# A change to a kernel

A Trainium2 kernel in Tile for eight cores. Each change is traced through the code before it is run; then its result is given, and at the end why.

## The reference

~~~python
import numpy as np
import jax
import jax.numpy as jnp
def _softmax(x, axis=-1):
    return jax.nn.softmax(x, axis=axis)
def _gelu(x):
    return jax.nn.gelu(x, approximate=True)
def _silu(x):
    return jax.nn.silu(x)
def _sigmoid(x):
    return jax.nn.sigmoid(x)
def _layernorm(x, axis=-1, eps=1e-05):
    m = jnp.mean(x, axis=axis, keepdims=True)
    v = jnp.var(x, axis=axis, keepdims=True)
    return (x - m) / jnp.sqrt(v + eps)
def _scatter_add(tgt, idx, src, axis=0):
    return tgt.at[idx].add(src)
def _segment_sum(src, seg, n):
    return jax.ops.segment_sum(src, seg, n)
kernel_name = 'mk_cond_resid_d1_seqx_r4_d7d879'
def setup_float32(seed: int=0):
    np.random.seed(seed)
    _w = jnp.asarray
    def _rec_inputs():
        import jax
        import jax.numpy as jnp
        _rk = jax.random.key(0)
        x = -0.0005207 + 1.001 * jax.random.normal(jax.random.fold_in(_rk, 1), (16, 256, 256), jnp.float32)
        _lenS = 256 - jax.random.randint(jax.random.fold_in(_rk, 7), (16,), 0, max(1, 256 // 4) + 1, jnp.int32)
        _lenS2 = 256 - jax.random.randint(jax.random.fold_in(_rk, 8), (16,), 0, max(1, 256 // 4) + 1, jnp.int32)
        fside_Bx8_0 = jax.random.uniform(jax.random.fold_in(_rk, 11), (16, 8), jnp.float32, 0.0, 0.556406)
        condB_sharedgateprob = jax.random.uniform(jax.random.fold_in(_rk, 12), (16,), jnp.float32, 0.0, 0.794948)
        return (x, fside_Bx8_0, condB_sharedgateprob)
    x, fside_Bx8_0, condB_sharedgateprob = _rec_inputs()
    def _L0_cond_setup():
        import jax, jax.numpy as jnp
        import numpy as np
        E, B, S, D, F = (8, 2, 256, 256, 1024)
        key = jax.random.key(0)
        ks = jax.random.split(key, 9)
        sc_d = 1.0 / np.sqrt(D)
        sc_f = 1.0 / np.sqrt(F)
        hidden_states = jax.random.normal(ks[0], (B, S, D), dtype=jnp.float32)
        gating_probs = jax.nn.softmax(jax.random.normal(ks[1], (B, E), dtype=jnp.float32), axis=-1)
        shared_gate_prob = jax.nn.sigmoid(jax.random.normal(ks[2], (B, 1), dtype=jnp.float32))
        Wg = jax.random.normal(ks[3], (E, D, F), dtype=jnp.float32) * sc_d
        Wu = jax.random.normal(ks[4], (E, D, F), dtype=jnp.float32) * sc_d
        Wd = jax.random.normal(ks[5], (E, F, D), dtype=jnp.float32) * sc_f
        Sg = jax.random.normal(ks[6], (D, F), dtype=jnp.float32) * sc_d
        Su = jax.random.normal(ks[7], (D, F), dtype=jnp.float32) * sc_d
        Sd = jax.random.normal(ks[8], (F, D), dtype=jnp.float32) * sc_f
        return {'hidden_states': hidden_states, 'gating_probs': gating_probs, 'shared_gate_prob': shared_gate_prob, 'Wg': Wg, 'Wu': Wu, 'Wd': Wd, 'Sg': Sg, 'Su': Su, 'Sd': Sd}
    _L0_cond_all = _L0_cond_setup()
    _L0_cond_in = {k: v for k, v in _L0_cond_all.items() if k in ('Wg', 'Wu', 'Wd', 'Sg', 'Su', 'Sd')}
    del _L0_cond_all
    return {'x': x, 'fside_Bx8_0': fside_Bx8_0, 'condB_sharedgateprob': condB_sharedgateprob, 'L0_cond_Wg': _L0_cond_in['Wg'], 'L0_cond_Wu': _L0_cond_in['Wu'], 'L0_cond_Wd': _L0_cond_in['Wd'], 'L0_cond_Sg': _L0_cond_in['Sg'], 'L0_cond_Su': _L0_cond_in['Su'], 'L0_cond_Sd': _L0_cond_in['Sd']}
def reference_float32(x, fside_Bx8_0, condB_sharedgateprob, L0_cond_Wg, L0_cond_Wu, L0_cond_Wd, L0_cond_Sg, L0_cond_Su, L0_cond_Sd):
    import jax
    import jax.numpy as jnp
    def _L0_cond_ref(hidden_states, gating_probs, shared_gate_prob, Wg, Wu, Wd, Sg, Su, Sd):
        import jax, jax.numpy as jnp
        import numpy as np
        E, B, S, D, F = (8, 2, 256, 256, 1024)
        h = hidden_states
        g = jnp.einsum('bsd,edf->ebsf', h, Wg)
        u = jnp.einsum('bsd,edf->ebsf', h, Wu)
        expert_outs = jnp.einsum('ebsf,efd->ebsd', jax.nn.silu(g) * u, Wd)
        expert_output = jnp.einsum('be,ebsd->bsd', gating_probs, expert_outs)
        shared = jnp.einsum('bsf,fd->bsd', jax.nn.silu(h @ Sg) * (h @ Su), Sd)
        sg = shared_gate_prob[:, :, None]
        return (1.0 - sg) * expert_output + sg * shared
    x = x + _L0_cond_ref(x, fside_Bx8_0, condB_sharedgateprob[:, None], L0_cond_Wg, L0_cond_Wu, L0_cond_Wd, L0_cond_Sg, L0_cond_Su, L0_cond_Sd)
    return x
_drawn_inputs = setup_float32
def setup_float32(seed=0):
    import zlib
    import numpy as np
    out = dict(_drawn_inputs(seed))
    spreads = {}
    factors = {}
    for name, (base, spread) in spreads.items():
        noise = np.random.default_rng([zlib.crc32(name.encode()), seed]).standard_normal(out[name].shape)
        drawn = base * np.exp(spread * noise) if base else spread * noise
        out[name] = jnp.asarray(drawn.astype(out[name].dtype))
    for name, factor in factors.items():
        out[name] = (out[name] * factor).astype(out[name].dtype)
    return out
def setup_inputs():
    return {k: jnp.asarray(v).astype(jnp.bfloat16) for k, v in setup_float32(0).items()}
def reference(**inputs):
    out = reference_float32(**{k: v.astype(jnp.float32) for k, v in inputs.items()})
    return jax.tree.map(lambda v: v.astype(jnp.bfloat16), out)
~~~

## The kernel

This version passes the check below.

~~~python
from contextlib import ExitStack
from concourse import mybir, masks
from concourse.libnrt import PhysicalAddress, logical_to_physical_core_id
from concourse.kernels.custom_comms.operand import get_peer_info
BF = mybir.dt.bfloat16
F32 = mybir.dt.float32
ACT = mybir.ActivationFunctionType
ALU = mybir.AluOpType
ENG = mybir.EngineType
E, F, D = 9, 1024, 256
GROUPS = [list(range(8))]
QUARTERS = [slice(d, d + 64) for d in (0, 128, 64, 192)]
LAG = (5, 6)
TOKENS = (256, 192, 64)
TAIL = 24
LEAD = 1
def input_shard_spec():
    s = ("core_a", "core_b", "hbm")
    return {"x": (s, None, None), "fside_Bx8_0": (s, None), "condB_sharedgateprob": (s,)}
def gather_to_rank0(tc, cc, pieces, waits):
    for arm in tc.SwitchCoreId([ENG.Pool, ENG.SP]):
        node = arm.pa.node_id
        base = arm.logical - arm.logical % 8
        r = arm.logical - base
        pa0 = PhysicalAddress.from_phys(logical_to_physical_core_id(base, node), node_id=node)
        if r:
            peer = get_peer_info(arm.pa, pa0)
            for sem, _, parts, _ in pieces:
                for src, dst in parts:
                    cc.remote_dma(dst(r), src, remote_sem=sem, local_sem=sem, pid=pa0.pnc,
                                  routing_id=pa0.rid, dma_engine_mask=peer.peer_dma_mask)
            for sem, _, parts, _ in pieces:
                cc.wait_inc(sem, bin(peer.peer_dma_mask).count("1") * len(parts),
                            acquire_for_writing=[src for src, _ in parts], block_collective=True)
        else:
            total = 0
            for k in range(1, 8):
                pk = PhysicalAddress.from_phys(logical_to_physical_core_id(base + k, node), node_id=node)
                total += bin(get_peer_info(pk, pa0).peer_dma_mask).count("1")
            for k, piece in enumerate(pieces):
                piece[3](True)
                if k == 0:
                    cc.wait_entry_barrier(synchronizes=[p[1] for p in pieces])
                for sem, sent in waits:
                    if sent[-1] is piece:
                        cc.wait_inc(sem, total * sum(len(p[2]) for p in sent), acquire=[p[1] for p in sent])
                        for p in sent:
                            p[3](False)
def kernel(tc, ins, outs):
    nc = tc.nc
    out = outs[0].rearrange("b s d -> (b s) d").rearrange("(r n) d -> n r d", r=8)
    xrows = ins["x"].rearrange("b s d -> (b s) d")
    x = ins["x"].rearrange("b s d -> (b s) d").rearrange("(q p) d -> p q d", p=128)
    Wg, Wu, Wd = ins["L0_cond_Wg"], ins["L0_cond_Wu"], ins["L0_cond_Wd"]
    Sg, Su, Sd = ins["L0_cond_Sg"], ins["L0_cond_Su"], ins["L0_cond_Sd"]
    with ExitStack() as ctx:
        const = ctx.enter_context(tc.sbuf_pool(name="const", bufs=1))
        work = ctx.enter_context(tc.sbuf_pool(name="work", bufs=5))
        pairs = ctx.enter_context(tc.sbuf_pool(name="pairs", bufs=3))
        keep = ctx.enter_context(tc.sbuf_pool(name="keep", bufs=1))
        pg = ctx.enter_context(tc.psum_pool(name="pg", bufs=3))
        pu = ctx.enter_context(tc.psum_pool(name="pu", bufs=3))
        pacc = ctx.enter_context(tc.psum_pool(name="pacc", bufs=2))
        xs = const.tile([128, 2, D], BF, name="xs")
        wg = [const.tile([128, 2, F], BF, name=f"wg{e}") for e in range(E)]
        wu = [const.tile([128, 2, F], BF, name=f"wu{e}") for e in range(E)]
        wd = [const.tile([128, 8, D], BF, name=f"wd{e}") for e in range(E)]
        gsrc = [(Wg[e] if e < 8 else Sg).rearrange("(c p) f -> p c f", p=128) for e in range(E)]
        usrc = [(Wu[e] if e < 8 else Su).rearrange("(c p) f -> p c f", p=128) for e in range(E)]
        dsrc = [(Wd[e] if e < 8 else Sd).rearrange("(c p) f -> p c f", p=128) for e in range(E)]
        gp = const.tile([128, 2, 8], BF, name="gp")
        sg = const.tile([128, 2], BF, name="sg")
        ident = const.tile([128, 128], BF, name="ident")
        warm = const.tile([128, 128], BF, name="warm")
        xq0 = const.tile([128, D], BF, name="xq0")
        xq1 = const.tile([128, 128], BF, name="xq1")
        every = [const.tile([128, 7, 2, D], BF, name=f"every{p}") for p in range(2)]
        every_q = [const.tile([32, 7, D], BF, name=f"every_q{i}") for i in range(2)]
        arrivals = (*every_q[::-1], *every[::-1])
        def load_gu(e, lo, hi):
            f = slice(lo * 128, hi * 128)
            nc.sync.dma_start(out=wg[e][:, :, f], in_=gsrc[e][:, :, f])
            nc.sync.dma_start(out=wu[e][:, :, f], in_=usrc[e][:, :, f])
        def load_d(e, lo, hi):
            nc.sync.dma_start(out=wd[e][:, lo:hi], in_=dsrc[e][:, lo:hi])
        xT = const.tile([128, 2, 2, 128], BF, name="xT")
        xT2 = const.tile([128, 2, 256], BF, name="xT2")
        with tc.manual_schedule(engines={ENG.SP, ENG.Pool, ENG.Activation}):
            nc.gpsimd.dma_start(out=gp[:].rearrange("p b e -> p (b e)"),
                                in_=ins["fside_Bx8_0"].rearrange("b e -> (b e)").partition_broadcast(128))
            nc.gpsimd.dma_start(out=sg[:], in_=ins["condB_sharedgateprob"][:].partition_broadcast(128))
            masks.make_identity(nc, ident[:])
            nc.sync.dma_start(out=xs[:, 0], in_=x[:, 0])
            load_gu(0, 0, 2)
            nc.sync.dma_start_transpose(out=xT[:, 1], in_=xrows[128:256])
            nc.vector.memset(warm[:], 0.0)
            nc.vector.memset(xq0[96:128], 0.0)
            nc.scalar.activation(out=wg[0][:, 0, 256:257], in_=warm[:, 0:1], func=ACT.Silu)
            nc.scalar.dma_start(out=wg[0][:, :, 256:512], in_=gsrc[0][:, :, 256:512])
            nc.scalar.dma_start(out=wu[0][:, :, 256:512], in_=usrc[0][:, :, 256:512])
            load_gu(0, 4, 6)
            load_gu(0, 6, 8)
            load_gu(1, 0, 2)
            load_d(0, 0, 4)
            load_gu(1, 2, 4)
            load_gu(1, 4, 6)
            load_d(0, 4, 8)
            load_gu(1, 6, 8)
            for e in range(2, 4):
                for c in range(0, 8, 4):
                    load_gu(e, c, c + 4)
                    load_d(e - 1, c, c + 4)
            for e in range(4, E + 1):
                for c in range(0, 8, 4 if e == 8 else 8):
                    if e < E:
                        load_gu(e, c, c + (4 if e == 8 else 8))
                for c in range(0, 8, 4):
                    load_d(e - 1, c, c + 4)
                if e == 6:
                    for q in range(2):
                        nc.sync.dma_start_transpose(out=xT2[:, :, q * 128:q * 128 + 128],
                                                    in_=xrows[256 + q * 128:384 + q * 128])
                    for q in range(1, 2):
                        nc.sync.dma_start(out=xs[:, q], in_=x[:, q])
                    nc.sync.dma_start(out=xq0[64:96], in_=xrows[448:480])
                    for dh in range(2):
                        nc.sync.dma_start(out=xq1[64 + dh * 32:96 + dh * 32],
                                          in_=xrows[480:512, dh * 128:(dh + 1) * 128])
        coef = const.tile([128, 2, E], F32, name="coef")
        om = const.tile([128, 2], F32, name="om")
        hsum, wsum, hpair = {}, {}, {}
        h2 = keep.tile([128, 8 * E, TOKENS[2]], BF, name="h2")
        sm = const.tile([128, 7, 128], F32, name="sm")
        r = [const.tile([128, 128], F32, name=f"r{i}") for i in range(4)]
        def sum_weights(w, v, eng):
            eng.tensor_add(out=w[:, :, 0:2], in0=v[:, :, :, 0:128], in1=v[:, :, :, 128:256])
            eng.tensor_sub(out=w[:, :, 2:4].rearrange("p i a d -> p i (a d)"), in0=v[:, :, 0], in1=v[:, :, 1])
            eng.tensor_add(out=w[:, :, 4], in0=v[:, :, 0, 0:128], in1=v[:, :, 1, 128:256])
        def sum_weights_half(n):
            w = pairs.tile([128, 2, 5, 128], BF, name="wsum", bufs=5)
            e, c = divmod(n % 18 * 4, 8)
            sum_weights(w, wd[e][:, c:c + 4].rearrange("p (i j) d -> p i j d", j=2),
                        nc.gpsimd if n in (19, 21, 27, 29, 31, 33, 35) else nc.vector)
            wsum[n] = w
        def sum_hidden_half(n):
            t = pairs.tile([128, 2, 5, 128], BF, name="hsum", bufs=5)
            h, m = hpair[n], TOKENS[n // 18] // 2
            nc.vector.tensor_add(out=t[:, :, 0:2, 0:m], in0=h[:, :, 0].rearrange("p i (a d) -> p i a d", a=2),
                                 in1=h[:, :, 1].rearrange("p i (a d) -> p i a d", a=2))
            nc.vector.tensor_sub(out=t[:, :, 2:4, 0:m], in0=h[:, :, :, m:2 * m], in1=h[:, :, :, 0:m])
            nc.vector.tensor_add(out=t[:, :, 4, 0:m], in0=h[:, :, 0, 0:m], in1=h[:, :, 1, m:2 * m])
            hsum[n] = t
        def down_products(p, k):
            n, i = divmod(p * 36 + k, 2)
            e, c = divmod(k * 2, 8)
            m = TOKENS[p] // 2
            h, t, w = hpair[n][:, i], hsum[n][:, i, :, 0:m], wsum[n][:, i]
            ha, hb = h[:, 0, 0:m], h[:, 1, m:2 * m]
            ba, bb = wd[e][:, c, 0:128], wd[e][:, c + 1, 128:256]
            if k == 0:
                m_acc[p] = [pacc.tile([128, 4, 128], F32, name=f"m{p}{i}", tag="acc") for i in range(2)]
            for m1, (a, b) in enumerate(((t[:, 4], w[:, 4]), (hb, w[:, 2]), (t[:, 0], bb), (t[:, 3], w[:, 1]),
                                         (t[:, 1], ba), (ha, w[:, 3]), (t[:, 2], w[:, 0]))):
                dst = m_acc[p][m1 // 4][:, m1 % 4]
                if p:
                    dst, a, b = dst[:, 0:m], b, a
                nc.tensor.matmul(dst, a, b, start=k == 0 and m1 % 4 == 0, stop=k == 35, skip_group_check=True)
        m_acc = {}
        def take_products(p):
            m = 128 if p == 0 else TOKENS[p] // 2
            for i in range(2):
                n = 4 - i
                nc.scalar.copy(out=sm[:, 4 * i:4 * i + n, 0:m], in_=m_acc[p][i][:, 0:n, 0:m])
        def combine_products(p, xb, yb):
            m = 128 if p == 0 else TOKENS[p] // 2
            m1, n4, m5, n7, m2, m3, m6 = [sm[:, i, 0:m] for i in range(7)]
            c11, c12, c21, c22 = [t[:, 0:m] for t in r]
            v = nc.vector
            w = nc.gpsimd if p else v
            yield lambda: v.tensor_sub(out=c11, in0=m1, in1=n4)
            yield lambda: w.tensor_add(out=c12, in0=m3, in1=m5)
            yield lambda: w.tensor_sub(out=c21, in0=m2, in1=n4)
            yield lambda: w.tensor_sub(out=c22, in0=m1, in1=m2)
            yield lambda: v.tensor_sub(out=c11, in0=c11, in1=m5)
            yield lambda: w.tensor_add(out=c22, in0=c22, in1=m3)
            yield lambda: w.tensor_add(out=yb(1, 0), in0=c21, in1=xb(1, 0))
            yield lambda: w.tensor_add(out=yb(0, 1), in0=c12, in1=xb(0, 1))
            yield lambda: v.tensor_sub(out=c11, in0=c11, in1=n7)
            yield lambda: w.tensor_add(out=c22, in0=c22, in1=m6)
            yield lambda: v.tensor_add(out=yb(0, 0), in0=c11, in1=xb(0, 0))
            yield lambda: w.tensor_add(out=yb(1, 1), in0=c22, in1=xb(1, 1))
        items = [(p, e, c0) for p in range(2) for e in range(E) for c0 in range(0, 8, 2)]
        items += [(2, e, c0) for e in range(E) for c0 in range(0, 8, 4)]
        b = [(2, e, c0) for e in range(E) for c0 in range(0, 8, 2)]
        state = {}
        def project(dst, w, it, q=None):
            p, e, c0 = it
            xt = (lambda k: xT[:, :, k], lambda k: xT2[:, k, 0:192], lambda k: xT2[:, k, 192:256])[p]
            if it == (0, 0, 0):
                for k in range(2):
                    for j in range(2):
                        nc.tensor.matmul(dst[:, j, q * 128:(q + 1) * 128], w[:, k, j * 128:(j + 1) * 128],
                                         xT[:, q, k], start=j + k + q == 0, stop=k == 1, skip_group_check=True)
                return
            for j in range(dst.shape[1]):
                for k in range(2):
                    nc.tensor.matmul(dst[:, j, :], w[:, k, (c0 + j) * 128:(c0 + j + 1) * 128],
                                     xt(k), start=k == 0, stop=k == 1)
        def gate_up(it):
            p, e, c0 = it
            n = TOKENS[p]
            g = pg.tile([128, 2, 256], F32, name="g")[:].rearrange("p j t -> p (j t)")
            u = pu.tile([128, 2, 256], F32, name="u")[:].rearrange("p j t -> p (j t)")
            s = work.tile([128, 2, 256], BF, name="s")[:].rearrange("p j t -> p (j t)")
            v = work.tile([128, 2, 256], BF, name="v")[:].rearrange("p j t -> p (j t)")
            g, u, s, v = [t[:, 0:(4 if p == 2 else 2) * n].rearrange("p (j t) -> p j t", t=n) for t in (g, u, s, v)]
            if it == (0, 0, 0):
                for q in range(2):
                    project(g, wg[e], it, q)
                    project(u, wu[e], it, q)
            else:
                project(g, wg[e], it)
            nc.scalar.activation(out=s, in_=g, func=ACT.Silu)
            if it != (0, 0, 0):
                project(u, wu[e], it)
            if p == 2:
                h = h2[:, e * 8 + c0:e * 8 + c0 + 4]
                nc.vector.scalar_tensor_tensor(out=h, in0=u, scalar=coef[:, 1, e:e + 1], in1=s,
                                               op0=ALU.mult, op1=ALU.mult)
                for c in range(0, 4, 2):
                    state[p, e, c0 + c] = h[:, c:c + 2]
            else:
                k, i = divmod(p * 36 + c0 // 2 + e * 4, 2)
                if i == 0:
                    hpair[k] = pairs.tile([128, 2, 2, 256], BF, name="hpair", bufs=5)[:, :, :, 0:n]
                h = hpair[k][:, i]
                nc.scalar.activation(out=v, in_=u, func=ACT.Copy, scale=coef[:, p, e:e + 1])
                nc.vector.tensor_mul(out=h, in0=s, in1=v)
                if i:
                    sum_hidden_half(k)
                    sum_weights_half(k)
                state[it] = h
        def down_by_fours(pair, acc, t):
            for i, it in enumerate(pair):
                p, e, c0 = it
                h = state[it]
                for j in range(2):
                    o = i * 64 + j * 32
                    nc.tensor.matmul(acc[o:o + 32, :], h[:, j, t:t + 32], wd[e][:, c0 + j, :],
                                     start=e == 0 and c0 < 4, stop=e == E - 1 and c0 >= 4, skip_group_check=True)
        def down_last_quarter(lo, hi, late, t):
            chunks = [(it, j) for it in b for j in range(2)]
            first, rest = chunks[:-TAIL], chunks[-TAIL:]
            n = len(first) // 2 - LEAD
            work = []
            for g in range(4):
                rows = slice(g * 32, (g + 1) * 32)
                dh = slice(g % 2 * 128, (g % 2 + 1) * 128)
                side = first[:n] if g < 2 else first[n:]
                work.append([((lo, hi)[g // 2][rows, :], c, dh, i == 0, i == len(side) - 1) for i, c in enumerate(side)]
                            + [(late[g // 2][rows, :], c, QUARTERS[g], i == 0, i == TAIL - 1)
                               for i, c in enumerate(rest)])
            busy = [0] * 4
            while any(work):
                g = min((g for g in range(4) if work[g]), key=lambda g: (busy[g], g))
                dst, ((p, e, c0), j), d, start, stop = work[g].pop(0)
                nc.tensor.matmul(dst, state[p, e, c0][:, j, t:t + 32], wd[e][:, c0 + j, d], start=start, stop=stop,
                                 skip_group_check=True)
                busy[g] += d.stop - d.start
        y = const.tile([128, 2, D], BF, name="y")
        yT = const.tile([128, 2, TOKENS[1]], BF, name="yT")
        y1 = const.tile([128, 2, D], BF, name="y1")
        def finish(cc, p, ys):
            ev = every[p]
            blocks = [(q, slice(0, min(128, TOKENS[p] - q * 128))) for q in range(2)]
            def store(own):
                for q, o in blocks:
                    rows = out[p * 256 + q * 128:p * 256 + q * 128 + o.stop]
                    if own:
                        nc.sync.dma_start(out=rows[:, 0], in_=ys[o, q])
                    else:
                        nc.sync.dma_start(out=rows[:, 1:8], in_=ev[o, :, q])
            if p == 0:
                parts = [(ys.rearrange("p q d -> p (q d)"), lambda r: ev[:, r - 1].rearrange("p q d -> p (q d)"))]
            else:
                parts = [(ys[o, q], lambda r, q=q, o=o: ev[o, r - 1, q]) for q, o in blocks]
            return cc.sems[p], ev[:].rearrange("p r q d -> p r (q d)"), parts, store
        def finish_third_quarter(cc, acc):
            part = const.tile([64, D], F32, name="part_q0")
            sums = [const.tile([32, D], F32, name=f"sum_q0{i}") for i in range(2)]
            yq = const.tile([32, D], BF, name="yq0")
            ev, rows = every_q[0], out[448:480]
            nc.vector.tensor_add(out=part[:], in0=acc[64:128], in1=xq0[64:128])
            for i in range(2):
                o = slice(i * 32, (i + 1) * 32)
                nc.vector.tensor_add(out=sums[i][:], in0=acc[o], in1=part[o])
            nc.vector.tensor_add(out=yq[:], in0=sums[0][:], in1=sums[1][:])
            def store(own):
                if own:
                    nc.gpsimd.dma_start(out=rows[:, 0], in_=yq[:])
                else:
                    nc.sync.dma_start(out=rows[:, 1:8], in_=ev[:])
            return cc.sems[2], ev[:], [(yq[:], lambda r: ev[:, r - 1])], store
        def fold_last_quarter(lo, hi):
            part = const.tile([64, 128], F32, name="part_q1")
            early = const.tile([128, 64], F32, name="early_q1")
            for c in range(0, 128, 64):
                nc.vector.tensor_add(out=part[:, c:c + 64], in0=hi[64:128, c:c + 64], in1=xq1[64:128, c:c + 64])
            for i in range(2):
                d = slice(i * 64, (i + 1) * 64)
                nc.vector.tensor_add(out=early[d], in0=lo[0:64, d], in1=part[:, d])
            return early
        def finish_last_quarter(cc, late, early):
            yq = const.tile([128, 64], BF, name="yq1")
            ev, rows = every_q[1], out[480:512]
            for i in range(2):
                rs = slice(i * 64, (i + 1) * 64)
                nc.vector.tensor_add(out=yq[rs], in0=late[i][rs], in1=early[rs])
            parts = [(yq[k * 32:(k + 1) * 32], d) for k, d in enumerate(QUARTERS)]
            own = const.tile([32, D], BF, name="own_q1")
            for src, d in parts:
                nc.vector.tensor_copy(out=own[:, d], in_=src)
            def store(mine):
                if mine:
                    nc.gpsimd.dma_start(out=rows[:, 0], in_=own[:])
                else:
                    nc.sync.dma_start(out=rows[:, 1:8], in_=ev[:])
            return cc.sems[3], ev[:], [(src, lambda r, d=d: ev[:, r - 1, d]) for src, d in parts], store
        with tc.manual_schedule(engines={ENG.PE, ENG.DVE, ENG.Activation}):
            dummy = pu.tile([128, 512], F32, name="dummy", tag="u")
            def warmup(n):
                for _ in range(n):
                    nc.tensor.matmul(dummy[:, 0:128], warm[:], warm[:], start=True, stop=True)
            warmup(17)
            for c in range(2):
                pt = pg.tile([128, 128], BF, name=f"pt{c}", tag="g")
                nc.tensor.transpose(pt[:], xs[:, 0, c * 128:(c + 1) * 128], ident[:])
                nc.vector.tensor_copy(out=xT[:, 0, c], in_=pt[:])
            warmup(3)
            nc.vector.tensor_scalar(out=om[:], in0=sg[:], scalar1=-1.0, scalar2=1.0, op0=ALU.mult, op1=ALU.add)
            for blk in range(2):
                nc.vector.tensor_scalar(out=coef[:, blk, 0:8], in0=gp[:, blk, :], scalar1=om[:, blk:blk + 1],
                                        scalar2=None, op0=ALU.mult)
            nc.vector.tensor_copy(out=coef[:, :, 8], in_=sg[:])
            combine = [combine_products(0, lambda t, d: xs[:, t, d * 128:(d + 1) * 128],
                                        lambda t, d: y[:, t, d * 128:(d + 1) * 128]),
                       combine_products(1, lambda t, d: xT2[:, d, t * 96:(t + 1) * 96],
                                        lambda t, d: yT[:, d, t * 96:(t + 1) * 96])]
            for i, it in enumerate(items):
                gate_up(it)
                if it == (0, 7, 0):
                    for t in arrivals:
                        head = t[0:1].rearrange("p r q d -> p (r q d)") if len(t.shape) == 4 else \
                            t[0:1].rearrange("p r d -> p (r d)")
                        nc.gpsimd.tensor_copy(out=head[:, 0:1], in_=state[0, 7, 0][0:1, 0, 0:1])
                    cc = ctx.enter_context(tc.collective(replica_groups=GROUPS, sems=4,
                                                         shared_outs=[t[:] for t in arrivals]))
                for p in range(2):
                    k = i - LAG[p] - 36 * p
                    if 0 <= k < 36:
                        down_products(p, k)
                    if k == 35:
                        take_products(p)
                    if k > 35:
                        for _ in range(2):
                            for step in combine[p]:
                                step()
                                break
                if i == 46:
                    first = finish(cc, 0, y[:])
                    gather_to_rank0(tc, cc, [first], [(first[0], [first])])
                if i == 60:
                    nc.tensor.addr_align(256, offset=250)
            pt = pg.tile([128, 2, D], BF, name="y1t", tag="g")
            for d in range(2):
                for t in range(0, TOKENS[1], 32):
                    o = t % 128
                    nc.tensor.transpose(pt[o:o + 32, t // 128, d * 128:(d + 1) * 128], yT[:, d, t:t + 32], ident[:])
            for q in range(2):
                o = slice(0, min(128, TOKENS[1] - q * 128))
                nc.scalar.copy(out=y1[o, q], in_=pt[o, q])
            second = finish(cc, 1, y1[:])
            gather_to_rank0(tc, cc, [second], [(second[0], [second])])
            acc = pacc.tile([128, D], F32, name="acc_q0", tag="acc")
            for i in range(0, 36, 2):
                down_by_fours(b[i:i + 2], acc, 0)
            third = finish_third_quarter(cc, acc)
            lo, hi = [pg.tile([128, 128], F32, name=f"acc_q1{n}", tag="g") for n in ("lo", "hi")]
            late = [pu.tile([128, 64], F32, name=f"acc_q1{n}", tag="u") for n in range(2)]
            down_last_quarter(lo, hi, late, 32)
            early = fold_last_quarter(lo, hi)
            last = finish_last_quarter(cc, late, early)
            nc.sync.clobber_nop(outs=[nc.sync.lower_ap(every[0][:])])
            gather_to_rank0(tc, cc, [third, last], [(p[0], [p]) for p in (third, last)])
~~~

## The check

Each version is built for the chip and then run in the instruction-level simulator with its race detector on. The run must end, and the outputs must be finite and agree with the reference within bounds. A version can fail by a data race, a semaphore race, a deadlock, NaN or inf, wrong values, a read of memory that it has not written, or a refusal by the build. The simulator fills memory that was never written with NaN and refuses most reads of bytes that still belong to an earlier tile. Tile gives a tile its slot at its first write; tiles of one tag take their slots in the order in which the code first writes them, while other ready work may be reordered; a deadlock over slots is found when the kernel is built.

## Change 1, to the kernel above

~~~diff
--- before.py
+++ after.py
@@ -12,6 +12,20 @@
 QUARTERS = [slice(d, d + 64) for d in (0, 128, 64, 192)]
 LAG = (5, 6)
 TOKENS = (256, 192, 64)
+H_SUMS = [[(9, 3, 4, 1), (10, 6, 7, 1)], [(11, 2, 7, 1), (12, 5, 8, 1)], [(13, 0, 2, -1), (14, 3, 7, -1)], [(15, 1, 4,
+          1), (16, 5, 7, 1)], [(17, 1, 9, 1)], [(18, 11, 8, -1)], [(19, 17, 13, 1)], [(20, 12, 10, -1)], [(21,
+          15, 5, -1)], [(22, 0, 10, -1)], [(23, 2, 10, -1)]]
+W_SUMS = [[(6, 0, 2, -1), (7, 1, 3, -1)], [(8, 0, 4, 1), (9, 4, 5, 1)], [(10, 1, 2, 1), (11, 2, 3, 1)], [(12, 0, 1, 1),
+          (13, 1, 5, 1)], [(14, 7, 9, -1)], [(15, 6, 14, 1)], [(16, 7, 5, -1)], [(17, 1, 4, -1)]]
+PRODUCTS = [(10, 8), (14, 6), (9, 2), (18, 9), (17, 10), (19, 1), (20, 4), (1, 11), (16, 14), (21, 7), (7, 15), (22, 12),
+            (5, 16), (2, 13), (23, 17)]
+C_SUMS = [[15, 2, 4, -1], [16, 8, 12, -1], [17, 5, 15, 1], [18, 10, 16, -1], [19, 0, 11, 1], [20, 14, 17, 1], [21, 19,
+          20, -1], [22, 7, 13, 1], [23, 17, 22, 1], [24, 1, 2, 1], [25, 18, 24, 1], [26, 7, 9, 1], [27, 12, 15,
+          1], [28, 26, 27, 1], [29, 0, 6, 1], [30, 29, 18, -1], [31, 3, 6, 1], [32, 13, 14, -1], [33, 16, 31,
+          1], [34, 32, 33, -1]]
+C_OUT = [(21, 1), (23, 1), (25, 1), (28, -1), (30, 1), (34, 1)]
+POOL_GROUPS = (0, 1, 2, 3, 4, 6, 8, 10)
+LAG3 = 7
 TAIL = 24
 LEAD = 1
 def input_shard_spec():
@@ -55,7 +69,7 @@
     Sg, Su, Sd = ins["L0_cond_Sg"], ins["L0_cond_Su"], ins["L0_cond_Sd"]
     with ExitStack() as ctx:
         const = ctx.enter_context(tc.sbuf_pool(name="const", bufs=1))
-        work = ctx.enter_context(tc.sbuf_pool(name="work", bufs=5))
+        work = ctx.enter_context(tc.sbuf_pool(name="work", bufs=4))
         pairs = ctx.enter_context(tc.sbuf_pool(name="pairs", bufs=3))
         keep = ctx.enter_context(tc.sbuf_pool(name="keep", bufs=1))
         pg = ctx.enter_context(tc.psum_pool(name="pg", bufs=3))
@@ -64,7 +78,8 @@
         xs = const.tile([128, 2, D], BF, name="xs")
         wg = [const.tile([128, 2, F], BF, name=f"wg{e}") for e in range(E)]
         wu = [const.tile([128, 2, F], BF, name=f"wu{e}") for e in range(E)]
-        wd = [const.tile([128, 8, D], BF, name=f"wd{e}") for e in range(E)]
+        wdall = const.tile([128, 8 * E, D], BF, name="wdall")
+        wd = [wdall[:, e * 8:(e + 1) * 8] for e in range(E)]
         gsrc = [(Wg[e] if e < 8 else Sg).rearrange("(c p) f -> p c f", p=128) for e in range(E)]
         usrc = [(Wu[e] if e < 8 else Su).rearrange("(c p) f -> p c f", p=128) for e in range(E)]
         dsrc = [(Wd[e] if e < 8 else Sd).rearrange("(c p) f -> p c f", p=128) for e in range(E)]
@@ -128,28 +143,87 @@
                                           in_=xrows[480:512, dh * 128:(dh + 1) * 128])
         coef = const.tile([128, 2, E], F32, name="coef")
         om = const.tile([128, 2], F32, name="om")
-        hsum, wsum, hpair = {}, {}, {}
-        h2 = keep.tile([128, 8 * E, TOKENS[2]], BF, name="h2")
-        sm = const.tile([128, 7, 128], F32, name="sm")
+        hsum, wsum, hpair, hsum3, wsum3 = {}, {}, {}, {}, {}
+        NH, NW, PRE = len([op for ins in H_SUMS for op in ins]), len([op for ins in W_SUMS for op in ins]), 2
+        sm = const.tile([128, 960], F32, name="sm")
+        sm7 = sm[:, 0:896].rearrange("p (i t) -> p i t", t=128)
+        sm15 = sm[:].rearrange("p (i t) -> p i t", t=64)
         r = [const.tile([128, 128], F32, name=f"r{i}") for i in range(4)]
         def sum_weights(w, v, eng):
             eng.tensor_add(out=w[:, :, 0:2], in0=v[:, :, :, 0:128], in1=v[:, :, :, 128:256])
             eng.tensor_sub(out=w[:, :, 2:4].rearrange("p i a d -> p i (a d)"), in0=v[:, :, 0], in1=v[:, :, 1])
             eng.tensor_add(out=w[:, :, 4], in0=v[:, :, 0, 0:128], in1=v[:, :, 1, 128:256])
         def sum_weights_half(n):
-            w = pairs.tile([128, 2, 5, 128], BF, name="wsum", bufs=5)
+            if n % 2 == 0:
+                wsum[-1] = pairs.tile([128, NW * 256], BF, name="wsum", bufs=2)
+            w = wsum[-1][:, n % 2 * 1280:n % 2 * 1280 + 1280].rearrange("p (i k d) -> p i k d", i=2, k=5)
             e, c = divmod(n % 18 * 4, 8)
             sum_weights(w, wd[e][:, c:c + 4].rearrange("p (i j) d -> p i j d", j=2),
-                        nc.gpsimd if n in (19, 21, 27, 29, 31, 33, 35) else nc.vector)
+                        nc.vector)
             wsum[n] = w
         def sum_hidden_half(n):
-            t = pairs.tile([128, 2, 5, 128], BF, name="hsum", bufs=5)
+            t = pairs.tile([128, 15 * 128], BF, name="hsum", bufs=3)[:, 0:1280].rearrange("p (i k d) -> p i k d", i=2, k=5)
             h, m = hpair[n], TOKENS[n // 18] // 2
             nc.vector.tensor_add(out=t[:, :, 0:2, 0:m], in0=h[:, :, 0].rearrange("p i (a d) -> p i a d", a=2),
                                  in1=h[:, :, 1].rearrange("p i (a d) -> p i a d", a=2))
             nc.vector.tensor_sub(out=t[:, :, 2:4, 0:m], in0=h[:, :, :, m:2 * m], in1=h[:, :, :, 0:m])
             nc.vector.tensor_add(out=t[:, :, 4, 0:m], in0=h[:, :, 0, 0:m], in1=h[:, :, 1, m:2 * m])
             hsum[n] = t
+        def emit_sum(eng, ins, block, slot, base):
+            def term(i):
+                idx = [op[i] for op in ins]
+                if len(idx) == 1:
+                    return block(slice(idx[0], idx[0] + 1)) if idx[0] < base else slot(slice(idx[0] - base, idx[0] - base + 1))
+                return block(slice(idx[0], idx[1] + 1, idx[1] - idx[0]))
+            lo = ins[0][0] - base
+            f = eng.tensor_add if ins[0][3] > 0 else eng.tensor_sub
+            f(out=slot(slice(lo, lo + len(ins))), in0=term(1), in1=term(2))
+        def weight_steps(g):
+            if g == 3:
+                w = keep.tile([128, 8 * E * TOKENS[2]], BF, name="h2")[:, 0:NW * 256]
+            elif g in POOL_GROUPS:
+                w = pairs.tile([128, NW * 256], BF, name="wpre", bufs=PRE)[:]
+            else:
+                w = pairs.tile([128, NW * 256], BF, name="wsum", bufs=2)[:]
+            w = w.rearrange("p (i t d) -> p i t d", t=2, d=128)
+            v = wdall[:, g * 6:g * 6 + 6].rearrange("p (t k) (j d) -> p (k j) t d", t=2, j=2)
+            wsum3[g] = (v, w)
+            for ins in W_SUMS:
+                yield lambda ins=ins: emit_sum(nc.gpsimd if g in POOL_GROUPS else nc.vector, ins,
+                                               lambda sl: v[:, sl], lambda sl: w[:, sl], 6)
+        def hidden_sums(g):
+            h = hpair[1, g][:].rearrange("p (t k) (i d) -> p (k i) t d", t=2, i=3)
+            t = pairs.tile([128, NH * 128], BF, name="hsum", bufs=3)[:].rearrange("p (i t d) -> p i t d", t=2, d=64)
+            hsum3[g] = (h, t)
+            for ins in H_SUMS:
+                emit_sum(nc.vector, ins, lambda sl: h[:, sl], lambda sl: t[:, sl], 9)
+        def down_group(g, part):
+            if g == part == 0:
+                m_acc[1] = [pacc.tile([128, 8, 64], F32, name=f"m1{i}", tag="acc") for i in range(2)]
+            todo = [(tr, m) for tr in range(2) for m in range(15)]
+            (h, t), (v, w) = hsum3[g], wsum3[g]
+            for tr, m in todo[part * 10:part * 10 + 10]:
+                a, b = PRODUCTS[m]
+                a = h[:, a, tr] if a < 9 else t[:, a - 9, tr]
+                b = v[:, b, tr] if b < 6 else w[:, b - 6, tr]
+                nc.tensor.matmul(m_acc[1][m // 8][:, m % 8], b, a, start=g + tr == 0 and m % 8 == 0,
+                                 stop=g == 11 and tr == 1, skip_group_check=True)
+        def take_group():
+            for i in range(2):
+                n = 8 - i
+                nc.scalar.copy(out=sm15[:, 8 * i:8 * i + n], in_=m_acc[1][i][:, 0:n])
+        def combine_group():
+            csum = pairs.tile([128, NW * 128], F32, name="csum", tag="wsum", bufs=2)[:].rearrange("p (i t) -> p i t", t=64)
+            def ref(i):
+                return sm15[:, i] if i < 15 else csum[:, i - 15]
+            for d, x0, x1, sign in C_SUMS:
+                yield lambda: (nc.vector.tensor_add if sign > 0 else nc.vector.tensor_sub)(
+                    out=ref(d), in0=ref(x0), in1=ref(x1))
+            for k, (i, sign) in enumerate(C_OUT):
+                t, d = divmod(k, 2)
+                o = slice(t * 64, (t + 1) * 64)
+                yield lambda: (nc.vector.tensor_add if sign > 0 else nc.vector.tensor_sub)(
+                    out=yT[:, d, o], in0=xT2[:, d, o], in1=ref(i))
         def down_products(p, k):
             n, i = divmod(p * 36 + k, 2)
             e, c = divmod(k * 2, 8)
@@ -170,10 +244,10 @@
             m = 128 if p == 0 else TOKENS[p] // 2
             for i in range(2):
                 n = 4 - i
-                nc.scalar.copy(out=sm[:, 4 * i:4 * i + n, 0:m], in_=m_acc[p][i][:, 0:n, 0:m])
+                nc.scalar.copy(out=sm7[:, 4 * i:4 * i + n, 0:m], in_=m_acc[p][i][:, 0:n, 0:m])
         def combine_products(p, xb, yb):
             m = 128 if p == 0 else TOKENS[p] // 2
-            m1, n4, m5, n7, m2, m3, m6 = [sm[:, i, 0:m] for i in range(7)]
+            m1, n4, m5, n7, m2, m3, m6 = [sm7[:, i, 0:m] for i in range(7)]
             c11, c12, c21, c22 = [t[:, 0:m] for t in r]
             v = nc.vector
             w = nc.gpsimd if p else v
@@ -224,19 +298,27 @@
             if it != (0, 0, 0):
                 project(u, wu[e], it)
             if p == 2:
+                if "h2" not in state:
+                    state["h2"] = keep.tile([128, 8 * E * TOKENS[2]], BF, name="h2")[:].rearrange("p (c t) -> p c t", t=TOKENS[2])
+                h2 = state["h2"]
                 h = h2[:, e * 8 + c0:e * 8 + c0 + 4]
                 nc.vector.scalar_tensor_tensor(out=h, in0=u, scalar=coef[:, 1, e:e + 1], in1=s,
                                                op0=ALU.mult, op1=ALU.mult)
                 for c in range(0, 4, 2):
                     state[p, e, c0 + c] = h[:, c:c + 2]
             else:
-                k, i = divmod(p * 36 + c0 // 2 + e * 4, 2)
-                if i == 0:
-                    hpair[k] = pairs.tile([128, 2, 2, 256], BF, name="hpair", bufs=5)[:, :, :, 0:n]
-                h = hpair[k][:, i]
+                k, i = divmod(c0 // 2 + e * 4, 2 + p)
+                if i == 0 and p == 0:
+                    hpair[k] = pairs.tile([128, 1152], BF, name="hpair", bufs=4)[:, 0:1024].rearrange(
+                        "p (i j t) -> p i j t", i=2, j=2)
+                elif i == 0:
+                    hpair[1, k] = pairs.tile([128, 1152], BF, name="hpair", bufs=4)[:].rearrange("p (c t) -> p c t", t=192)
+                h = hpair[1, k][:, 2 * i:2 * i + 2] if p else hpair[k][:, i]
                 nc.scalar.activation(out=v, in_=u, func=ACT.Copy, scale=coef[:, p, e:e + 1])
                 nc.vector.tensor_mul(out=h, in0=s, in1=v)
-                if i:
+                if p and i == 2:
+                    hidden_sums(k)
+                elif p == 0 and i:
                     sum_hidden_half(k)
                     sum_weights_half(k)
                 state[it] = h
@@ -286,15 +368,15 @@
                 parts = [(ys[o, q], lambda r, q=q, o=o: ev[o, r - 1, q]) for q, o in blocks]
             return cc.sems[p], ev[:].rearrange("p r q d -> p r (q d)"), parts, store
         def finish_third_quarter(cc, acc):
-            part = const.tile([64, D], F32, name="part_q0")
-            sums = [const.tile([32, D], F32, name=f"sum_q0{i}") for i in range(2)]
+            part = work.tile([128, D], F32, name="part_q0", tag="s")[0:64]
+            sums = [work.tile([128, D], F32, name=f"sum_q0{i}", tag="s")[0:32] for i in range(2)]
             yq = const.tile([32, D], BF, name="yq0")
             ev, rows = every_q[0], out[448:480]
-            nc.vector.tensor_add(out=part[:], in0=acc[64:128], in1=xq0[64:128])
+            nc.vector.tensor_add(out=part, in0=acc[64:128], in1=xq0[64:128])
             for i in range(2):
                 o = slice(i * 32, (i + 1) * 32)
-                nc.vector.tensor_add(out=sums[i][:], in0=acc[o], in1=part[o])
-            nc.vector.tensor_add(out=yq[:], in0=sums[0][:], in1=sums[1][:])
+                nc.vector.tensor_add(out=sums[i], in0=acc[o], in1=part[o])
+            nc.vector.tensor_add(out=yq[:], in0=sums[0], in1=sums[1])
             def store(own):
                 if own:
                     nc.gpsimd.dma_start(out=rows[:, 0], in_=yq[:])
@@ -344,8 +426,7 @@
             nc.vector.tensor_copy(out=coef[:, :, 8], in_=sg[:])
             combine = [combine_products(0, lambda t, d: xs[:, t, d * 128:(d + 1) * 128],
                                         lambda t, d: y[:, t, d * 128:(d + 1) * 128]),
-                       combine_products(1, lambda t, d: xT2[:, d, t * 96:(t + 1) * 96],
-                                        lambda t, d: yT[:, d, t * 96:(t + 1) * 96])]
+                       combine_group()]
             for i, it in enumerate(items):
                 gate_up(it)
                 if it == (0, 7, 0):
@@ -355,17 +436,34 @@
                         nc.gpsimd.tensor_copy(out=head[:, 0:1], in_=state[0, 7, 0][0:1, 0, 0:1])
                     cc = ctx.enter_context(tc.collective(replica_groups=GROUPS, sems=4,
                                                          shared_outs=[t[:] for t in arrivals]))
-                for p in range(2):
-                    k = i - LAG[p] - 36 * p
-                    if 0 <= k < 36:
-                        down_products(p, k)
-                    if k == 35:
-                        take_products(p)
-                    if k > 35:
-                        for _ in range(2):
-                            for step in combine[p]:
-                                step()
-                                break
+                k = i - LAG[0]
+                if 0 <= k < 36:
+                    down_products(0, k)
+                if k == 35:
+                    take_products(0)
+                if k > 35:
+                    for _ in range(2):
+                        for step in combine[0]:
+                            step()
+                            break
+                g, part = divmod(i - 36 - LAG3, 3)
+                if 0 <= g < 12:
+                    down_group(g, part)
+                    if (g, part) == (11, 2):
+                        take_group()
+                if g >= 12:
+                    for _ in range(4):
+                        for step in combine[1]:
+                            step()
+                            break
+                if it[0] == 0 and it[1] in (2, 3, 4, 5) and it[2] == 0:
+                    for step in weight_steps(it[1] - 2):
+                        step()
+                if i >= 36 and (i - 36) % 3 == 1:
+                    g = (i - 36) // 3 + 1
+                    if g < 12 and g not in wsum3:
+                        for step in weight_steps(g):
+                            step()
                 if i == 46:
                     first = finish(cc, 0, y[:])
                     gather_to_rank0(tc, cc, [first], [(first[0], [first])])
~~~

### Trace

1. The diff in order.
 - Tables H_SUMS, W_SUMS, PRODUCTS, C_SUMS, C_OUT, POOL_GROUPS and LAG3=7 are new. They describe a 15-product scheme.
 - `work` goes from 5 to 4 bufs. The nine `wd` tiles become views of `wdall`.
 - `sm` becomes [128,960] F32 with views `sm7` and `sm15`. `h2` becomes a late tile in `keep`, a slot shared with weight group 3.
 - `wsum` has 2 bufs of 12*256 BF, `hsum` 3 of 1920 BF, `hpair` 4 of 1152 BF, and new tag `wpre` has 2.
 - New functions: `emit_sum`, `weight_steps`, `hidden_sums`, `down_group`, `take_group`, `combine_group` (`csum` under tag `wsum`).
 - `gate_up` groups block-1 items by three. `part_q0` and `sum_q0*` move to tag `s`. The main loop is rewired for p=1.

2. Is there space? Bytes per partition.
 - Const: 1024 (xs) + 110592 (weights) + 1316 (gp, sg, ident, warm, xq0, xq1) + 21504 (arrivals) + 2048 (xT, xT2) + 80 + 3840 (sm) + 2048 (r) + 2816 (y, yT, y1) + 1920 (yq0, part_q1, early, yq1, own) = 147188.
 - Others: work 4*2048 = 8192; wsum 2*6144 = 12288; hsum 3*3840 = 11520; hpair 4*2304 = 9216; wpre 12288; keep 9216.
 - Total 209908. The Trainium skill's SBUF page gives about 208 KiB usable, 212992. About 3 KiB remain, so the listed tiles fit.

3. Do p=0 slots turn over without a cycle?
 - `wsum` tile T is first written at i=4T+1 and last read by `down_products` at i=4T+8. Tile T+2 is written at 4T+9, after that read.
 - `hsum` n: written at 2n+1, read to 2n+6, its successor written at 2n+7.
 - `hpair` n: written at 2n, read to 2n+6, reused at 2n+8.
 Every wait points backwards in the written order.

4. The same for p=1.
 - `hpair[1,g]`: written from i=36+3g, read by `down_group(g,·)` at 43+3g..45+3g, reused at 48+3g. The first one, at 36, takes tile 14's slot, whose last read is at 34.
 - `hsum` g: written at 38+3g, read to 45+3g, reused at 47+3g.
 - `wsum` holds groups 5, 7, 9, 11, written at 49, 55, 61, 67. Group 9 takes group 5's slot, read to 60. `csum` is first written at i=79 over group 9, read to 72.
 These close too.

5. Can `wpre` with two bufs hang Pool? Groups 0 and 1 are coded at i=8 and 12, group 2 at 16. Group 2 needs group 0's slot, free after PE's i=45. Nothing PE runs before that needs group 2, which is first read at i=49. Group 4, coded at i=46, waits for PE's i=48, again without needing anything behind it; the gather coded at i=46 gates no PE work. Group 3 in `keep` is read to i=54, while `h2` is first written at i=72. That is a stall at most, not a cycle.

6. PSUM. `m_acc[1]` is two [128,8,64] F32 tiles, one 2 KiB bank each. `start=g + tr == 0 and m % 8 == 0` fires once per bank, on products 0 and 8. By the skill's PSUM page `first_mm` clears the whole bank's bits, and later first products find clear bits and overwrite. `take_group` at i=78 copies 8 and 7 blocks into `sm15`, and all 15 are written. Closed.

7. Paired sums in `emit_sum`: H pair (11,2,7),(12,5,8) gives slices 2,5 and 7,8, both below base 9. W pair (12,0,1),(13,1,5) gives 0,1 and 1,5 below 6. Single ops read slots already made: h19 = h17+h13, w15 = w6+w14. The highest W slot is 17, twelve slots, so within NW. `csum` uses 20 of 24 blocks. No unwritten read arises.

8. Do the tables compute the wanted product? The blocks come from `"p (t k) (i d) -> p (k i) t d"` with i=3, so h index = 3*k + i, with k the f-chunk and i the token block of 64. Weights use `(k j)`, so w index = 2*k + j. Wanted for token block 0, column half 1: h0*w1 + h3*w3 + h6*w5.

9. Expand output k=1 of C_OUT, (23,+), written to token block 0 and d=1. s23 = s17+s22, s17 = p5+s15, s15 = p2-p4, s22 = p7+p13.
 - p5 = h19*w1 = (h0+h1-h2+h3+h4)w1; p2 = (h3+h4)w2; p4 = h17*w10 = (h1+h3+h4)(w1+w2).
 - So s17 = (h0-h2)w1 - h1*w2.
 - p7 = h1(w2+w3), p13 = h2(w1+w5).
 - s23 = h0*w1 + h1*w3 + h2*w5.
 The contraction runs over h0, h1, h2. In the kernel's numbering those are three token blocks of f-chunk k=0, not three f-chunks of token block 0.

10. Could one table row be misread? Check others.
 - s21 = p0+p11-(p14+s17). The terms in (h6+h7) cancel: w0+w4-w0-w1+w1-w4 = 0. What is left is h0*w0+h0*w1-h2*w1+h2*w4-s17 = h0*w0+h1*w2+h2*w4.
 - s25 = (p1+p2)+(p10-p8+p12) = h3*w0+h4*w2+h5*w4.
 All three agree: the tables expect h numbered 3*token + chunk. They are a sound scheme for that numbering, while the view numbers 3*chunk + token.

11. Does a later step transpose it back? `down_group` takes `h[:, a, tr]` with a straight from PRODUCTS, and `hidden_sums` passes the same `h`. The weight view keeps k as the chunk. `combine_group` writes `t, d = divmod(k, 2)`, token block and column half. Nothing exchanges k and i, so token block 0 receives chunk-0 hidden values of blocks 0, 1, 2 weighted by three different chunks' `Wd`.

12. Size of the error: `yT = xT2 ± C` for rows 256 to 447 of each core. Of the nine blocks only the diagonal ones (0, 4, 8) sit in place; two thirds of the contraction pairs an unrelated hidden block with each weight. The error is of the order of the expert term itself, all finite. `yT` goes through the transposes to `y1` and out.

13. Tag `s` moves: `part_q0` at [128,256] F32 is 1024 bytes, equal to `s`. Three tiles over four slots, each written before read. Closed.

14. Weighing: spaces, slots and banks close on the printed lines, with the narrow SBUF margin the only build risk. The exchanged block numbering of the hidden operand is certain on every schedule and reaches 192 rows per core. The forecast is finite but wrong values.

Verdict before the run: it gives wrong values (chance of passing: 5 in 100).

### Result

The version gave wrong values.

~~~text
AssertionError: relative error 2.872107e-01 > 2e-2
assert 0.28721066932056266 < 0.02
~~~

## Trying a fix

Steps 8 to 11 found this fault. The relative error 2.872107e-01 against 2e-2 fits `yT` built from exchanged blocks. `H_SUMS` and `PRODUCTS` must use 3*chunk + token. Renumbering them keeps the view's single step; `(i k)` would have none.

~~~diff
--- before.py
+++ after.py
@@ -13,11 +13,11 @@
 LAG = (5, 6)
 TOKENS = (256, 192, 64)
-H_SUMS = [[(9, 3, 4, 1), (10, 6, 7, 1)], [(11, 2, 7, 1), (12, 5, 8, 1)], [(13, 0, 2, -1), (14, 3, 7, -1)], [(15, 1, 4,
-          1), (16, 5, 7, 1)], [(17, 1, 9, 1)], [(18, 11, 8, -1)], [(19, 17, 13, 1)], [(20, 12, 10, -1)], [(21,
-          15, 5, -1)], [(22, 0, 10, -1)], [(23, 2, 10, -1)]]
+H_SUMS = [[(9, 1, 4, 1), (10, 2, 5, 1)], [(11, 6, 5, 1), (12, 7, 8, 1)], [(13, 0, 6, -1)], [(14, 1, 5, -1)], [(15, 3, 4,
+          1), (16, 7, 5, 1)], [(17, 3, 9, 1)], [(18, 11, 8, -1)], [(19, 17, 13, 1)], [(20, 12, 10, -1)], [(21,
+          15, 7, -1)], [(22, 0, 10, -1)], [(23, 6, 10, -1)]]
 W_SUMS = [[(6, 0, 2, -1), (7, 1, 3, -1)], [(8, 0, 4, 1), (9, 4, 5, 1)], [(10, 1, 2, 1), (11, 2, 3, 1)], [(12, 0, 1, 1),
           (13, 1, 5, 1)], [(14, 7, 9, -1)], [(15, 6, 14, 1)], [(16, 7, 5, -1)], [(17, 1, 4, -1)]]
-PRODUCTS = [(10, 8), (14, 6), (9, 2), (18, 9), (17, 10), (19, 1), (20, 4), (1, 11), (16, 14), (21, 7), (7, 15), (22, 12),
-            (5, 16), (2, 13), (23, 17)]
+PRODUCTS = [(10, 8), (14, 6), (9, 2), (18, 9), (17, 10), (19, 1), (20, 4), (3, 11), (16, 14), (21, 7), (5, 15), (22, 12),
+            (7, 16), (6, 13), (23, 17)]
 C_SUMS = [[15, 2, 4, -1], [16, 8, 12, -1], [17, 5, 15, 1], [18, 10, 16, -1], [19, 0, 11, 1], [20, 14, 17, 1], [21, 19,
           20, -1], [22, 7, 13, 1], [23, 17, 22, 1], [24, 1, 2, 1], [25, 18, 24, 1], [26, 7, 9, 1], [27, 12, 15,
~~~

With the renumbered blocks all six `C_OUT` sums expand to the wanted three-term products, signs included. The sums 13 and 14 are split because their second operands would be 6 and 5, a backward step that `emit_sum` cannot slice; every other pair ascends. `NH` stays 15, so no tile grows, and one Vector instruction per group is added. The remaining risk is bf16 rounding in the chained sums, which looks small against 2e-2. Chance of passing: 92 in 100.

The patched version passed the check.

The run confirms the renumbered `H_SUMS` and `PRODUCTS` in the simulator; the patched version was not run on a chip. The patch cures the fault: the tables now agree with the view, and the tiles, slots and 15 products stay. It gives up the paired instruction for sums 13 and 14, so `hidden_sums` issues twelve Vector instructions per group instead of eleven. The printed code shows no second place to mend.

## Why change 1 failed

A table that addresses operands by flat number is right only for the order in which the view forms that number. In `(k i)` the last letter varies fastest, so output (i, j) must sum h[3k+i]*w[2k+j] over k. The replaced code had no such numbering: `down_products` and `sum_hidden_half` took chunk and token half by explicit slices. The rule is algebra in the code, so a chip would compute the same wrong sums (not run).

The trace in hindsight. Steps 8 to 11, on which the forecast rests, hold. In step 5 the clause that the gather "gates no PE work" is too broad: weight groups 6, 8 and 10 are coded on Pool after it, and its `block_collective=True` wait runs on Pool and can delay them, though no cycle follows. Step 9 decided it, with step 8 supplying the two numberings; step 10 confirmed it on two more outputs and step 11 excluded a later exchange. The patched version settles the doubts of steps 3 to 6 and 13 for the build and simulator, because its buffer counts, slot order and banks are those of the failing version. The space margin of step 2 was settled by the failing version itself, which was built and ran as far as the comparison of values. No second fault showed, and no step rested on left-out lines.

To carry over. When a change adds a table-driven fast matrix product, expand at least one output symbolically and compare its block indices with the order in which the rearranged operand views number their blocks.
